# A change to a kernel

A Trainium2 kernel in raw Bass. Each change is traced through the code before it is run; then its result is given, and at the end why.

## The inputs

The reference program's inputs, by name, type and shape:

~~~text
x: float32 [32, 32, 256]
itok_B_0_7: int32 [32]
fside_8xS_0: float32 [8, 32]
L0_cond_weights: float32 [8, 32, 32]
L0_ffn_gate_w: float32 [256, 768]
L0_ffn_up_w: float32 [256, 768]
L0_ffn_down_w: float32 [768, 256]
L0_ffn_gate_scale: float32 [768]
L0_ffn_up_scale: float32 [768]
L0_ffn_down_scale: float32 [256]
~~~

## The kernel

This version passes the check below.

~~~python
from contextlib import ExitStack
import concourse.bass as bass
from concourse import mybir
ALU = mybir.AluOpType
ACT = mybir.ActivationFunctionType
F32 = mybir.dt.float32
F32R = mybir.dt.float32r
I32 = mybir.dt.int32
U32 = mybir.dt.uint32
P = 128
def adaln_ffn(
    nc: bass.Bass,
    x: bass.AP,
    subjects: bass.AP,
    bias: bass.AP,
    cond_w: bass.AP,
    gate_w: bass.AP,
    up_w: bass.AP,
    down_w: bass.AP,
    gate_scale: bass.AP,
    up_scale: bass.AP,
    down_scale: bass.AP,
    out: bass.AP,
):
    B, C, T = x.shape
    N, _, D = cond_w.shape
    HID = gate_w.shape[1]
    J = P // C
    G = B // J
    KC = T // P
    IC = HID // P
    HALVES = 2
    TOK = B * D // HALVES
    GH = G // HALVES
    GU = 2 * KC * P
    WCOL = GU + T
    STEPS = IC * HALVES
    LAG = 2
    assert C == D and TOK == 512 and B * C == G * P
    EXPONENT = 0x7F800000
    HALF_MORE = 0x00400000
    LEAST = 1.5 * 2.0 ** -6
    SHIFT = 2.0 ** (23 - 3)
    x_rows = x.rearrange("(g j) c t -> (j c) g t", j=J)
    out_rows = out.rearrange("(g j) c t -> (j c) g t", j=J)
    cond_rows = cond_w.rearrange("n c d -> c n d")
    gate_rows = gate_w.rearrange("(k p) i -> p k i", p=P)
    up_rows = up_w.rearrange("(k p) i -> p k i", p=P)
    down_rows = down_w.rearrange("(q p) t -> q p t", p=P)
    with ExitStack() as ctx:
        def sb(name, shape, dt=F32):
            return ctx.enter_context(nc.sbuf_tensor(name, shape, dt))
        def ps(name, shape):
            return ctx.enter_context(nc.psum_tensor(name, shape, F32))
        def sem(name):
            return ctx.enter_context(nc.semaphore(name))
        x_sb = sb("x_sb", [P, G, T])
        subj_i = sb("subj_i", [P, B], I32)
        cond_rep = sb("cond_rep", [P, N, D])
        bias_in = sb("bias_in", [64, D])
        bias_hl = sb("bias_hl", [64, D], F32R)
        scale_in = sb("scale_in", [2 * IC, P])
        scale_col = sb("scale_col", [P, 2 * IC])
        down_sc = sb("down_sc", [P, T])
        w_in = sb("w_in", [P, IC, WCOL])
        w_big = sb("w_big", [P, WCOL])
        w_sum = sb("w_sum", [P, WCOL])
        w_q = sb("w_q", [P, IC, WCOL], F32R)
        subj_f = sb("subj_f", [P, B])
        subj_g = sb("subj_g", [P, G])
        iota_n = sb("iota_n", [P, N])
        iota_p = sb("iota_p", [64, 1])
        ident = sb("ident", [2 * IC, 2 * IC])
        ones_f = sb("ones_f", [64, P])
        ones_r = sb("ones_r", [64, P], F32R)
        pick = sb("pick", [P, N, G], U32)
        cond_g = sb("cond_g", [P, G, D])
        cond_bd = sb("cond_bd", [P, G, P])
        bias_tok = sb("bias_tok", [64, B, D], F32R)
        h_hi = sb("h_hi", [P, HALVES, KC, TOK], F32R)
        h_lo = sb("h_lo", [P, HALVES, KC, TOK], F32R)
        silu = sb("silu", [P, 2, TOK])
        fuse = sb("fuse", [P, 2, TOK])
        f_hi = sb("f_hi", [P, LAG + 1, TOK], F32R)
        f_lo = sb("f_lo", [P, LAG + 1, TOK], F32R)
        y_sc = sb("y_sc", [P, G, T])
        res = sb("res", [P, G, T])
        acc = ps("acc", [P, 4, 512])
        gu = ps("gu", [P, 2, 2, 512])
        scale_ps = gu[:, 1, 0, 0:2 * IC]
        subj_in = sem("subj_in")
        cond_in = sem("cond_in")
        bias_ld = sem("bias_ld")
        scale_ld = sem("scale_ld")
        down_sc_ld = sem("down_sc_ld")
        x_ld = [sem(f"x_ld{n}") for n in range(HALVES)]
        gu_ld = [sem(f"gu_ld{i}") for i in range(IC)]
        down_ld = [sem(f"down_ld{i}") for i in range(IC)]
        bias_zeroed = sem("bias_zeroed")
        ident_zeroed = sem("ident_zeroed")
        iota_made = sem("iota_made")
        ident_made = sem("ident_made")
        ones_set = sem("ones_set")
        consts_made = sem("consts_made")
        subj_float = sem("subj_float")
        subj_placed = sem("subj_placed")
        picks_made = sem("picks_made")
        cond_picked = sem("cond_picked")
        cond_placed = sem("cond_placed")
        bias_round = sem("bias_round")
        bias_split = sem("bias_split")
        bias_made = sem("bias_made")
        ones_made = sem("ones_made")
        scale_tp = sem("scale_tp")
        scales_made = sem("scales_made")
        h_made = sem("h_made")
        h_hi_made = sem("h_hi_made")
        h_lo_made = sem("h_lo_made")
        quant_power = sem("quant_power")
        quant_big = sem("quant_big")
        quant_sum = sem("quant_sum")
        quant_done = sem("quant_done")
        gate_made = sem("gate_made")
        up_made = sem("up_made")
        silu_made = sem("silu_made")
        fuse_made = sem("fuse_made")
        f_hi_made = sem("f_hi_made")
        f_lo_made = sem("f_lo_made")
        down_made = sem("down_made")
        y_scaled = sem("y_scaled")
        res_made = sem("res_made")
        stored = sem("stored")
        block = ctx.enter_context(nc.Block())
        @block.sync
        def _(sp):
            sp.dma_start(subj_i[:], subjects.partition_broadcast(P)).then_inc(subj_in, 16)
            for j in range(J):
                sp.dma_start(cond_rep[j * C:(j + 1) * C], cond_rows).then_inc(cond_in, 16)
            sp.dma_start(x_sb[:, 0:GH], x_rows[:, 0:GH]).then_inc(x_ld[0], 16)
            sp.dma_start(x_sb[:, GH:G], x_rows[:, GH:G]).then_inc(x_ld[1], 16)
            for i in range(1, IC):
                cols = slice(i * P, (i + 1) * P)
                for part, rows in ((0, gate_rows), (1, up_rows)):
                    dst = w_in[:, i, part * KC * P:(part + 1) * KC * P].rearrange("p (k c) -> p k c", k=KC)
                    sp.dma_start(dst, rows[:, :, cols]).then_inc(gu_ld[i], 16)
                sp.dma_start(w_in[:, i, GU:WCOL], down_rows[i]).then_inc(down_ld[i], 16)
            for m in range(0, G, 2):
                sp.wait_ge(res_made, m + 2)
                sp.dma_start(out_rows[:, m:m + 2], res[:, m:m + 2]).then_inc(stored, 16)
            sp.wait_ge(stored, 16 * G // 2)
        @block.scalar
        def _(act):
            for part, rows in ((0, gate_rows), (1, up_rows)):
                dst = w_in[:, 0, part * KC * P:(part + 1) * KC * P].rearrange("p (k c) -> p k c", k=KC)
                act.dma_start(dst, rows[:, :, 0:P]).then_inc(gu_ld[0], 16)
            act.wait_ge(bias_zeroed, 1)
            for q in range(2):
                act.dma_start(bias_in[32 * q:32 * q + N], bias).then_inc(bias_ld, 16)
            act.dma_start(scale_in[0:IC], gate_scale.rearrange("(q p) -> q p", p=P)).then_inc(scale_ld, 16)
            act.dma_start(scale_in[IC:2 * IC], up_scale.rearrange("(q p) -> q p", p=P)).then_inc(scale_ld, 16)
            act.dma_start(w_in[:, 0, GU:WCOL], down_rows[0]).then_inc(down_ld[0], 16)
            act.dma_start(down_sc[:], down_scale.partition_broadcast(P)).then_inc(down_sc_ld, 16)
            act.wait_ge(cond_picked, N)
            act.wait_ge(consts_made, 1)
            for j in range(0, 2):
                rows = slice(j * C, (j + 1) * C)
                nc.scalar.copy(cond_bd[rows, :, j * D:(j + 1) * D], cond_g[rows]).then_inc(cond_placed, 1)
            act.wait_ge(scale_tp, 1)
            nc.scalar.copy(scale_col[:], scale_ps).then_inc(scales_made, 1)
            for n in range(HALVES):
                for k in range(KC):
                    act.wait_ge(h_made, KC * n + k + 1)
                    nc.scalar.copy(h_hi[:, n, k], acc[:, KC * n + k]).then_inc(h_hi_made, 1)
            act.wait_ge(scales_made, 1)
            def silu_of(s):
                act.wait_ge(gate_made, s + 1)
                if s >= 2:
                    act.wait_ge(fuse_made, s - 1)
                nc.scalar.activation(silu[:, s % 2], gu[:, s % 2, 0], ACT.Silu,
                                     scale=scale_col[:, s // 2:s // 2 + 1]).then_inc(silu_made, 1)
            def round_of(s):
                act.wait_ge(fuse_made, s + 1)
                if s > LAG:
                    act.wait_ge(down_made, s - LAG)
                nc.scalar.copy(f_hi[:, s % (LAG + 1)], fuse[:, s % 2]).then_inc(f_hi_made, 1)
            for s in range(STEPS):
                silu_of(s)
                if s >= 1:
                    round_of(s - 1)
            round_of(STEPS - 1)
        @block.gpsimd
        def _(pool):
            nc.gpsimd.memset(bias_in[:], 0.0).then_inc(bias_zeroed, 1)
            pool.wait_ge(bias_zeroed, 1)
            nc.gpsimd.iota(iota_n[:], [[1, N]], base=0, channel_multiplier=0,
                           allow_small_or_imprecise_dtypes=True).then_inc(iota_made, 1)
            pool.wait_ge(iota_made, 1)
            for q in range(2):
                nc.gpsimd.iota(iota_p[32 * q:32 * q + 32], [[0, 1]], base=0, channel_multiplier=1,
                               allow_small_or_imprecise_dtypes=True).then_inc(iota_made, 1)
                pool.wait_ge(iota_made, q + 2)
            nc.gpsimd.memset(ident[:], 0.0).then_inc(ident_zeroed, 1)
            pool.wait_ge(ident_zeroed, 1)
            nc.gpsimd.affine_select(out=ident[:], in_=ident[:], compare_op=ALU.not_equal, fill=1.0, base=0,
                                    pattern=[[-1, 2 * IC]], channel_multiplier=1).then_inc(ident_made, 1)
            pool.wait_ge(ident_made, 1)
            nc.gpsimd.memset(ones_f[:], 1.0).then_inc(ones_set, 1)
            pool.wait_ge(ones_set, 1)
            nc.gpsimd.memset(cond_bd[:], 0.0).then_inc(consts_made, 1)
            for m in range(G):
                pool.wait_ge(x_ld[m // GH], 16)
                pool.wait_ge(y_scaled, m + 1)
                nc.gpsimd.tensor_tensor(res[:, m], y_sc[:, m], x_sb[:, m], ALU.add).then_inc(res_made, 1)
        @block.vector
        def _(dve):
            def powers(i, lo, hi):
                nc.vector.tensor_scalar(w_big[:, lo:hi].bitcast(U32), w_in[:, i, lo:hi].bitcast(U32), EXPONENT,
                                        HALF_MORE, ALU.bitwise_and, ALU.bitwise_or).then_inc(quant_power, 1)
            def quantise(i, lo, hi, c, ld):
                dve.wait_ge(ld[i], 32 if ld is gu_ld else 16)
                if c >= 1:
                    dve.wait_ge(quant_done, c)
                powers(i, lo, hi)
                dve.wait_ge(quant_power, c + 1)
                nc.vector.tensor_scalar(w_big[:, lo:hi], w_big[:, lo:hi], LEAST, SHIFT,
                                        ALU.max, ALU.mult).then_inc(quant_big, 1)
                dve.wait_ge(quant_big, c + 1)
                nc.vector.tensor_tensor(w_sum[:, lo:hi], w_in[:, i, lo:hi], w_big[:, lo:hi],
                                        ALU.add).then_inc(quant_sum, 1)
                dve.wait_ge(quant_sum, c + 1)
                nc.vector.tensor_tensor(w_q[:, i, lo:hi], w_sum[:, lo:hi], w_big[:, lo:hi],
                                        ALU.subtract).then_inc(quant_done, 1)
            dve.wait_ge(subj_in, 16)
            nc.vector.tensor_copy(subj_f[:], subj_i[:]).then_inc(subj_float, 1)
            dve.wait_ge(subj_float, 1)
            for j in range(J):
                rows = slice(j * C, (j + 1) * C)
                nc.vector.tensor_copy(subj_g[rows], subj_f[rows].rearrange("p (g j) -> p g j", j=J)[:, :, j]
                                      ).then_inc(subj_placed, 1)
            dve.wait_ge(subj_placed, J)
            dve.wait_ge(consts_made, 1)
            nc.vector.tensor_tensor(pick[:], subj_g[:].unsqueeze(1).to_broadcast([P, N, G]),
                                    iota_n[:].unsqueeze(2).to_broadcast([P, N, G]),
                                    ALU.is_equal).then_inc(picks_made, 1)
            dve.wait_ge(picks_made, 1)
            dve.wait_ge(cond_in, 16 * J)
            for n in range(N):
                data = cond_rep[:, n].unsqueeze(1).to_broadcast([P, G, D])
                if n == 0:
                    nc.vector.tensor_copy(cond_g[:], data).then_inc(cond_picked, 1)
                else:
                    dve.wait_ge(cond_picked, n)
                    nc.vector.copy_predicated(cond_g[:], pick[:, n].unsqueeze(2).to_broadcast([P, G, D]),
                                              data).then_inc(cond_picked, 1)
            dve.wait_ge(cond_picked, N)
            for j in range(2, J):
                rows = slice(j * C, (j + 1) * C)
                nc.vector.tensor_copy(cond_bd[rows, :, j * D:(j + 1) * D], cond_g[rows]).then_inc(cond_placed, 1)
            nc.vector.tensor_copy(ones_r[:], ones_f[:]).then_inc(ones_made, 1)
            dve.wait_ge(bias_ld, 32)
            nc.vector.tensor_copy(bias_hl[:], bias_in[:]).then_inc(bias_round, 1)
            dve.wait_ge(bias_round, 1)
            nc.vector.tensor_tensor(bias_hl[32:64], bias_in[32:64], bias_hl[32:64].bitcast(F32),
                                    ALU.subtract).then_inc(bias_split, 1)
            dve.wait_ge(bias_split, 1)
            nc.vector.scalar_tensor_tensor(
                bias_tok[:], subj_f[0:64].unsqueeze(2).to_broadcast([64, B, D]), iota_p[:],
                bias_hl[:].bitcast(F32).unsqueeze(1).to_broadcast([64, B, D]),
                ALU.is_equal, ALU.mult).then_inc(bias_made, 1)
            quantise(0, 0, GU, 0, gu_ld)
            for n in range(HALVES):
                for k in range(KC):
                    dve.wait_ge(h_hi_made, KC * n + k + 1)
                    nc.vector.tensor_tensor(h_lo[:, n, k], acc[:, KC * n + k], h_hi[:, n, k].bitcast(F32),
                                            ALU.subtract).then_inc(h_lo_made, 1)
            quantise(0, GU, WCOL, 1, down_ld)
            def rest_of(s):
                dve.wait_ge(f_hi_made, s + 1)
                if s > LAG:
                    dve.wait_ge(down_made, s - LAG)
                nc.vector.tensor_tensor(f_lo[:, s % (LAG + 1)], fuse[:, s % 2],
                                        f_hi[:, s % (LAG + 1)].bitcast(F32),
                                        ALU.subtract).then_inc(f_lo_made, 1)
            dve.wait_ge(scales_made, 1)
            c = 2
            for s in range(STEPS):
                i = s // 2 + 1
                if i < IC:
                    if s % 2 == 0:
                        quantise(i, 0, GU, c, gu_ld)
                    else:
                        quantise(i, GU, WCOL, c, down_ld)
                    c += 1
                dve.wait_ge(up_made, s + 1)
                dve.wait_ge(silu_made, s + 1)
                if s >= 2:
                    dve.wait_ge(f_lo_made, s - 1)
                nc.vector.scalar_tensor_tensor(
                    fuse[:, s % 2], gu[:, s % 2, 1], scale_col[:, IC + s // 2:IC + s // 2 + 1], silu[:, s % 2],
                    ALU.mult, ALU.mult).then_inc(fuse_made, 1)
                if s >= 1:
                    rest_of(s - 1)
            rest_of(STEPS - 1)
            dve.wait_ge(down_sc_ld, 16)
            for m in range(G):
                dve.wait_ge(down_made, STEPS - HALVES + m // GH + 1)
                nc.vector.tensor_tensor(y_sc[:, m], acc[:, m // 2, (m % 2) * T:(m % 2 + 1) * T], down_sc[:],
                                        ALU.mult).then_inc(y_scaled, 1)
        @block.tensor
        def _(pe):
            pe.wait_ge(consts_made, 1)
            pe.wait_ge(scale_ld, 32)
            nc.tensor.matmul(scale_ps, scale_in[:], ident[:], start=True, stop=True).then_inc(scale_tp, 1)
            pe.wait_ge(cond_placed, J)
            pe.wait_ge(ones_made, 1)
            pe.wait_ge(bias_made, 1)
            for n in range(HALVES):
                pe.wait_ge(x_ld[n], 16)
                for k in range(KC):
                    bank = acc[:, KC * n + k]
                    for g in range(GH):
                        nc.tensor.matmul(bank[:, g * P:(g + 1) * P], x_sb[:, n * GH + g, k * P:(k + 1) * P],
                                         cond_bd[:, n * GH + g], start=(g == 0), stop=False,
                                         skip_group_check=True)
                    nc.tensor.matmul(bank, ones_r[:], bias_tok[:, n * TOK // D:(n + 1) * TOK // D], start=False,
                                     stop=True, skip_group_check=True).then_inc(h_made, 1)
            def gate_up(s):
                i, n = divmod(s, 2)
                if s >= 2:
                    pe.wait_ge(silu_made, s - 1)
                pe.wait_ge(quant_done, 2 * i + 1 if i else 1)
                for part, made in ((0, gate_made), (1, up_made)):
                    if part == 1 and s >= 2:
                        pe.wait_ge(fuse_made, s - 1)
                    if s == 1 and part == 0:
                        pe.wait_ge(scales_made, 1)
                    for v, (h, h_sem) in enumerate(((h_hi, h_hi_made), (h_lo, h_lo_made))):
                        for k in range(KC):
                            if s < 2 and part == 0:
                                pe.wait_ge(h_sem, KC * n + k + 1)
                            col = (part * KC + k) * P
                            last = nc.tensor.matmul(gu[:, s % 2, part], w_q[:, i, col:col + P], h[:, n, k],
                                                    start=(v == 0 and k == 0), stop=(v == 1 and k == KC - 1))
                    last.then_inc(made, 1)
            def down(s):
                i, n = divmod(s, 2)
                pe.wait_ge(quant_done, 2 * i + 2)
                for v, (f, f_sem) in enumerate(((f_hi, f_hi_made), (f_lo, f_lo_made))):
                    pe.wait_ge(f_sem, s + 1)
                    if s < 2:
                        pe.wait_ge(h_lo_made, KC * (n + 1))
                    for m in range(GH):
                        tile = n * GH + m
                        last = nc.tensor.matmul(acc[:, tile // 2, (tile % 2) * T:(tile % 2 + 1) * T],
                                                f[:, s % (LAG + 1), m * P:(m + 1) * P], w_q[:, i, GU:WCOL],
                                                start=(i == 0 and v == 0 and tile % 2 == 0),
                                                stop=(i == IC - 1 and v == 1), skip_group_check=True)
                last.then_inc(down_made, 1)
            for s in range(STEPS):
                gate_up(s)
                if s >= LAG:
                    down(s - LAG)
            for s in range(STEPS - LAG, STEPS):
                down(s)
_INS = ["x", "itok_B_0_7", "fside_8xS_0", "L0_cond_weights", "L0_ffn_gate_w", "L0_ffn_up_w", "L0_ffn_down_w",
        "L0_ffn_gate_scale", "L0_ffn_up_scale", "L0_ffn_down_scale"]
def kernel(**inputs):
    import numpy as _np
    import concourse.bacc as _bacc
    from concourse import mybir as _mybir
    from concourse.bass_utils import run_bass_kernel_spmd as _run
    nc = _bacc.Bacc("TRN2", target_bir_lowering=False, num_devices=1)
    arrays, args = {}, []
    for name in _INS:
        a = _np.ascontiguousarray(inputs[name])
        arrays[f"in_{name}_dram"] = a
        args.append(nc.dram_tensor(f"in_{name}_dram", a.shape, _mybir.dt.from_np(a.dtype), kind="ExternalInput").ap())
    shape = arrays["in_x_dram"].shape
    args.append(nc.dram_tensor("out_0_dram", shape, _mybir.dt.float32, kind="ExternalOutput").ap())
    adaln_ffn(nc, *args)
    r = _run(nc, [arrays], core_ids=[0])
    return r.results[0]["out_0_dram"]
~~~

## The check

Each version is built for the chip and then run in the instruction-level simulator with its race detector on. The run must end, and the outputs must be finite and agree with the reference within bounds. A version can fail by a data race, a semaphore race, a deadlock, NaN or inf, wrong values, a read of memory that it has not written, or a refusal by the build. The simulator fills memory that was never written with NaN and refuses most reads of bytes that still belong to an earlier tile.

## Change 1, to the kernel above

~~~diff
--- before.py
+++ after.py
@@ -3,6 +3,7 @@
 from concourse import mybir
 ALU = mybir.AluOpType
 ACT = mybir.ActivationFunctionType
+BF16 = mybir.dt.bfloat16
 F32 = mybir.dt.float32
 F32R = mybir.dt.float32r
 I32 = mybir.dt.int32
@@ -36,6 +37,10 @@
     WCOL = GU + T
     STEPS = IC * HALVES
     LAG = 2
+    SLOTS = 4
+    LAST = 2
+    WARM = 8
+    LOADS = ((0, 1), (1, 2), (2, 4), (4, 6))
     assert C == D and TOK == 512 and B * C == G * P
     EXPONENT = 0x7F800000
     HALF_MORE = 0x00400000
@@ -46,7 +51,7 @@
     cond_rows = cond_w.rearrange("n c d -> c n d")
     gate_rows = gate_w.rearrange("(k p) i -> p k i", p=P)
     up_rows = up_w.rearrange("(k p) i -> p k i", p=P)
-    down_rows = down_w.rearrange("(q p) t -> q p t", p=P)
+    down_rows = down_w.rearrange("(q p) t -> p q t", p=P)
     with ExitStack() as ctx:
         def sb(name, shape, dt=F32):
             return ctx.enter_context(nc.sbuf_tensor(name, shape, dt))
@@ -57,59 +62,66 @@
         x_sb = sb("x_sb", [P, G, T])
         subj_i = sb("subj_i", [P, B], I32)
         cond_rep = sb("cond_rep", [P, N, D])
-        bias_in = sb("bias_in", [64, D])
-        bias_hl = sb("bias_hl", [64, D], F32R)
+        bias_in = sb("bias_in", [N, D])
         scale_in = sb("scale_in", [2 * IC, P])
         scale_col = sb("scale_col", [P, 2 * IC])
         down_sc = sb("down_sc", [P, T])
         w_in = sb("w_in", [P, IC, WCOL])
-        w_big = sb("w_big", [P, WCOL])
-        w_sum = sb("w_sum", [P, WCOL])
+        w_big = sb("w_big", [P, IC, WCOL])
         w_q = sb("w_q", [P, IC, WCOL], F32R)
         subj_f = sb("subj_f", [P, B])
         subj_g = sb("subj_g", [P, G])
         iota_n = sb("iota_n", [P, N])
-        iota_p = sb("iota_p", [64, 1])
+        iota_p = sb("iota_p", [N, 1])
+        big_least = sb("big_least", [P, 1])
         ident = sb("ident", [2 * IC, 2 * IC])
-        ones_f = sb("ones_f", [64, P])
-        ones_r = sb("ones_r", [64, P], F32R)
+        warm = sb("warm", [P, TOK], BF16)
+        ones_f = sb("ones_f", [2, P])
+        ones_r = sb("ones_r", [2, P], F32R)
         pick = sb("pick", [P, N, G], U32)
+        pick_b = sb("pick_b", [N, B])
         cond_g = sb("cond_g", [P, G, D])
         cond_bd = sb("cond_bd", [P, G, P])
-        bias_tok = sb("bias_tok", [64, B, D], F32R)
+        bias_b = sb("bias_b", [B, 2, D], F32R)
+        bias_tok = sb("bias_tok", [2, B, D], F32R)
         h_hi = sb("h_hi", [P, HALVES, KC, TOK], F32R)
         h_lo = sb("h_lo", [P, HALVES, KC, TOK], F32R)
         silu = sb("silu", [P, 2, TOK])
-        fuse = sb("fuse", [P, 2, TOK])
-        f_hi = sb("f_hi", [P, LAG + 1, TOK], F32R)
-        f_lo = sb("f_lo", [P, LAG + 1, TOK], F32R)
+        fuse = sb("fuse", [P, SLOTS, TOK])
+        f_hi = sb("f_hi", [P, SLOTS, TOK], F32R)
+        f_lo = sb("f_lo", [P, SLOTS, TOK], F32R)
         y_sc = sb("y_sc", [P, G, T])
         res = sb("res", [P, G, T])
         acc = ps("acc", [P, 4, 512])
         gu = ps("gu", [P, 2, 2, 512])
+        warm_ps = gu[:, 0, 0]
         scale_ps = gu[:, 1, 0, 0:2 * IC]
+        bias_ps = gu[0:B, 1, 1, 0:D]
         subj_in = sem("subj_in")
         cond_in = sem("cond_in")
         bias_ld = sem("bias_ld")
         scale_ld = sem("scale_ld")
         down_sc_ld = sem("down_sc_ld")
         x_ld = [sem(f"x_ld{n}") for n in range(HALVES)]
-        gu_ld = [sem(f"gu_ld{i}") for i in range(IC)]
-        down_ld = [sem(f"down_ld{i}") for i in range(IC)]
-        bias_zeroed = sem("bias_zeroed")
+        gu_ld = [sem(f"gu_ld{i}") for i in range(len(LOADS))]
+        down_ld = [sem(f"down_ld{i}") for i in range(len(LOADS))]
+        warm_set = sem("warm_set")
+        iota_made = sem("iota_made")
         ident_zeroed = sem("ident_zeroed")
-        iota_made = sem("iota_made")
         ident_made = sem("ident_made")
         ones_set = sem("ones_set")
-        consts_made = sem("consts_made")
+        least_set = sem("least_set")
+        bd_zeroed = sem("bd_zeroed")
         subj_float = sem("subj_float")
         subj_placed = sem("subj_placed")
         picks_made = sem("picks_made")
+        bias_pick_made = sem("bias_pick_made")
         cond_picked = sem("cond_picked")
         cond_placed = sem("cond_placed")
-        bias_round = sem("bias_round")
-        bias_split = sem("bias_split")
-        bias_made = sem("bias_made")
+        bias_picked = sem("bias_picked")
+        bias_hi_made = sem("bias_hi_made")
+        bias_lo_made = sem("bias_lo_made")
+        bias_placed = sem("bias_placed")
         ones_made = sem("ones_made")
         scale_tp = sem("scale_tp")
         scales_made = sem("scales_made")
@@ -125,123 +137,159 @@
         silu_made = sem("silu_made")
         fuse_made = sem("fuse_made")
         f_hi_made = sem("f_hi_made")
-        f_lo_made = sem("f_lo_made")
+        f_lo_made = [sem(f"f_lo_made{n}") for n in range(HALVES)]
         down_made = sem("down_made")
+        y_made = sem("y_made")
         y_scaled = sem("y_scaled")
-        res_made = sem("res_made")
+        res_made = [sem(f"res_made{n}") for n in range(2)]
         stored = sem("stored")
         block = ctx.enter_context(nc.Block())
+        def gu_dst(i0, i1, part):
+            return w_in[:, i0:i1, part * KC * P:(part + 1) * KC * P].rearrange("p i (k c) -> p k i c", k=KC)
+        def gu_src(i0, i1, part):
+            return (gate_rows, up_rows)[part][:, :, i0 * P:i1 * P].rearrange("p k (i c) -> p k i c", c=P)
         @block.sync
         def _(sp):
             sp.dma_start(subj_i[:], subjects.partition_broadcast(P)).then_inc(subj_in, 16)
-            for j in range(J):
-                sp.dma_start(cond_rep[j * C:(j + 1) * C], cond_rows).then_inc(cond_in, 16)
             sp.dma_start(x_sb[:, 0:GH], x_rows[:, 0:GH]).then_inc(x_ld[0], 16)
+            for part in range(2):
+                for k in range(KC):
+                    sp.dma_start(gu_dst(0, 1, part)[:, k], gu_src(0, 1, part)[:, k]).then_inc(gu_ld[0], 16)
             sp.dma_start(x_sb[:, GH:G], x_rows[:, GH:G]).then_inc(x_ld[1], 16)
-            for i in range(1, IC):
-                cols = slice(i * P, (i + 1) * P)
-                for part, rows in ((0, gate_rows), (1, up_rows)):
-                    dst = w_in[:, i, part * KC * P:(part + 1) * KC * P].rearrange("p (k c) -> p k c", k=KC)
-                    sp.dma_start(dst, rows[:, :, cols]).then_inc(gu_ld[i], 16)
-                sp.dma_start(w_in[:, i, GU:WCOL], down_rows[i]).then_inc(down_ld[i], 16)
-            for m in range(0, G, 2):
-                sp.wait_ge(res_made, m + 2)
-                sp.dma_start(out_rows[:, m:m + 2], res[:, m:m + 2]).then_inc(stored, 16)
-            sp.wait_ge(stored, 16 * G // 2)
+            for n, (i0, i1) in enumerate(LOADS):
+                if n > 0:
+                    for part in range(2):
+                        for k in range(KC):
+                            sp.dma_start(gu_dst(i0, i1, part)[:, k], gu_src(i0, i1, part)[:, k]
+                                         ).then_inc(gu_ld[n], 16)
+                sp.dma_start(w_in[:, i0:i1, GU:WCOL], down_rows[:, i0:i1]).then_inc(down_ld[n], 16)
+                if n == 0:
+                    sp.wait_ge(bias_hi_made, 1)
+                    sp.wait_ge(bias_lo_made, 1)
+                    for v in range(2):
+                        sp.dma_start(bias_tok[v:v + 1].bitcast(F32), bias_b[:, v].bitcast(F32)).then_inc(bias_placed, 16)
+            for m0, m1 in ((0, GH), (GH, GH + 2), (GH + 2, G)):
+                for n in range(2):
+                    sp.wait_ge(res_made[n], m1 // 2)
+                sp.dma_start(out_rows[:, m0:m1], res[:, m0:m1]).then_inc(stored, 16)
+            sp.wait_ge(stored, 16 * 3)
         @block.scalar
         def _(act):
-            for part, rows in ((0, gate_rows), (1, up_rows)):
-                dst = w_in[:, 0, part * KC * P:(part + 1) * KC * P].rearrange("p (k c) -> p k c", k=KC)
-                act.dma_start(dst, rows[:, :, 0:P]).then_inc(gu_ld[0], 16)
-            act.wait_ge(bias_zeroed, 1)
-            for q in range(2):
-                act.dma_start(bias_in[32 * q:32 * q + N], bias).then_inc(bias_ld, 16)
-            act.dma_start(scale_in[0:IC], gate_scale.rearrange("(q p) -> q p", p=P)).then_inc(scale_ld, 16)
-            act.dma_start(scale_in[IC:2 * IC], up_scale.rearrange("(q p) -> q p", p=P)).then_inc(scale_ld, 16)
-            act.dma_start(w_in[:, 0, GU:WCOL], down_rows[0]).then_inc(down_ld[0], 16)
-            act.dma_start(down_sc[:], down_scale.partition_broadcast(P)).then_inc(down_sc_ld, 16)
+            for j in range(J):
+                act.dma_start(cond_rep[j * C:(j + 1) * C], cond_rows).then_inc(cond_in, 16)
+            def big(i, lo, hi, c):
+                act.wait_ge(quant_power, c + 1)
+                nc.scalar.activation(w_big[:, i, lo:hi], w_big[:, i, lo:hi], ACT.Relu, bias=big_least[:],
+                                     scale=SHIFT).then_inc(quant_big, 1)
+            act.wait_ge(bias_picked, 1)
+            nc.scalar.copy(bias_b[:, 0], bias_ps).then_inc(bias_hi_made, 1)
+            act.wait_ge(scale_tp, 1)
+            nc.scalar.copy(scale_col[:], scale_ps).then_inc(scales_made, 1)
+            act.wait_ge(least_set, 1)
+            big(0, 0, GU, 0)
             act.wait_ge(cond_picked, N)
-            act.wait_ge(consts_made, 1)
+            act.wait_ge(bd_zeroed, 1)
             for j in range(0, 2):
                 rows = slice(j * C, (j + 1) * C)
                 nc.scalar.copy(cond_bd[rows, :, j * D:(j + 1) * D], cond_g[rows]).then_inc(cond_placed, 1)
-            act.wait_ge(scale_tp, 1)
-            nc.scalar.copy(scale_col[:], scale_ps).then_inc(scales_made, 1)
             for n in range(HALVES):
                 for k in range(KC):
                     act.wait_ge(h_made, KC * n + k + 1)
                     nc.scalar.copy(h_hi[:, n, k], acc[:, KC * n + k]).then_inc(h_hi_made, 1)
             act.wait_ge(scales_made, 1)
+            big(0, GU, WCOL, 1)
+            big(1, 0, WCOL, 2)
             def silu_of(s):
                 act.wait_ge(gate_made, s + 1)
                 if s >= 2:
                     act.wait_ge(fuse_made, s - 1)
                 nc.scalar.activation(silu[:, s % 2], gu[:, s % 2, 0], ACT.Silu,
                                      scale=scale_col[:, s // 2:s // 2 + 1]).then_inc(silu_made, 1)
-            def round_of(s):
-                act.wait_ge(fuse_made, s + 1)
-                if s > LAG:
-                    act.wait_ge(down_made, s - LAG)
-                nc.scalar.copy(f_hi[:, s % (LAG + 1)], fuse[:, s % 2]).then_inc(f_hi_made, 1)
+            def round_of(s, cols, count):
+                act.wait_ge(fuse_made, count)
+                if s >= SLOTS:
+                    act.wait_ge(down_made, s - SLOTS + 1)
+                nc.scalar.copy(f_hi[:, s % SLOTS, cols], fuse[:, s % SLOTS, cols]).then_inc(f_hi_made, 1)
             for s in range(STEPS):
                 silu_of(s)
                 if s >= 1:
-                    round_of(s - 1)
-            round_of(STEPS - 1)
+                    round_of(s - 1, slice(0, TOK), s)
+                if s % 2 == 0 and s // 2 + 2 < IC:
+                    big(s // 2 + 2, 0, WCOL, s // 2 + 3)
+            for q in range(LAST):
+                round_of(STEPS - 1, slice(q * TOK // LAST, (q + 1) * TOK // LAST), STEPS + q)
         @block.gpsimd
         def _(pool):
-            nc.gpsimd.memset(bias_in[:], 0.0).then_inc(bias_zeroed, 1)
-            pool.wait_ge(bias_zeroed, 1)
+            pool.dma_start(bias_in[:], bias).then_inc(bias_ld, 16)
+            pool.dma_start(scale_in[0:IC], gate_scale.rearrange("(q p) -> q p", p=P)).then_inc(scale_ld, 16)
+            pool.dma_start(scale_in[IC:2 * IC], up_scale.rearrange("(q p) -> q p", p=P)).then_inc(scale_ld, 16)
+            nc.gpsimd.memset(warm[:], 0.0).then_inc(warm_set, 1)
+            pool.wait_ge(warm_set, 1)
             nc.gpsimd.iota(iota_n[:], [[1, N]], base=0, channel_multiplier=0,
                            allow_small_or_imprecise_dtypes=True).then_inc(iota_made, 1)
             pool.wait_ge(iota_made, 1)
-            for q in range(2):
-                nc.gpsimd.iota(iota_p[32 * q:32 * q + 32], [[0, 1]], base=0, channel_multiplier=1,
-                               allow_small_or_imprecise_dtypes=True).then_inc(iota_made, 1)
-                pool.wait_ge(iota_made, q + 2)
+            nc.gpsimd.iota(iota_p[:], [[0, 1]], base=0, channel_multiplier=1,
+                           allow_small_or_imprecise_dtypes=True).then_inc(iota_made, 1)
+            pool.wait_ge(iota_made, 2)
+            nc.gpsimd.memset(ones_f[:], 1.0).then_inc(ones_set, 1)
+            pool.wait_ge(ones_set, 1)
             nc.gpsimd.memset(ident[:], 0.0).then_inc(ident_zeroed, 1)
             pool.wait_ge(ident_zeroed, 1)
             nc.gpsimd.affine_select(out=ident[:], in_=ident[:], compare_op=ALU.not_equal, fill=1.0, base=0,
                                     pattern=[[-1, 2 * IC]], channel_multiplier=1).then_inc(ident_made, 1)
             pool.wait_ge(ident_made, 1)
-            nc.gpsimd.memset(ones_f[:], 1.0).then_inc(ones_set, 1)
-            pool.wait_ge(ones_set, 1)
-            nc.gpsimd.memset(cond_bd[:], 0.0).then_inc(consts_made, 1)
-            for m in range(G):
+            nc.gpsimd.memset(big_least[:], -LEAST * SHIFT).then_inc(least_set, 1)
+            nc.gpsimd.memset(cond_bd[:], 0.0).then_inc(bd_zeroed, 1)
+            pool.dma_start(down_sc[:], down_scale.partition_broadcast(P)).then_inc(down_sc_ld, 16)
+            for s in range(1, STEPS - 1, 2):
+                pool.wait_ge(f_hi_made, s + 1)
+                if s >= SLOTS:
+                    pool.wait_ge(down_made, s - SLOTS + 1)
+                nc.gpsimd.tensor_tensor(f_lo[:, s % SLOTS], fuse[:, s % SLOTS],
+                                        f_hi[:, s % SLOTS].bitcast(F32),
+                                        ALU.subtract).then_inc(f_lo_made[1], 1)
+            for m in range(1, G, 2):
                 pool.wait_ge(x_ld[m // GH], 16)
                 pool.wait_ge(y_scaled, m + 1)
-                nc.gpsimd.tensor_tensor(res[:, m], y_sc[:, m], x_sb[:, m], ALU.add).then_inc(res_made, 1)
+                nc.gpsimd.tensor_tensor(res[:, m], y_sc[:, m], x_sb[:, m], ALU.add).then_inc(res_made[1], 1)
         @block.vector
         def _(dve):
-            def powers(i, lo, hi):
-                nc.vector.tensor_scalar(w_big[:, lo:hi].bitcast(U32), w_in[:, i, lo:hi].bitcast(U32), EXPONENT,
+            def power(i, lo, hi, n_gu, n_down):
+                n = [n for n, (i0, i1) in enumerate(LOADS) if i0 <= i < i1][0]
+                if n_gu:
+                    dve.wait_ge(gu_ld[n], 16 * 2 * KC)
+                if n_down:
+                    dve.wait_ge(down_ld[n], 16)
+                nc.vector.tensor_scalar(w_big[:, i, lo:hi].bitcast(U32), w_in[:, i, lo:hi].bitcast(U32), EXPONENT,
                                         HALF_MORE, ALU.bitwise_and, ALU.bitwise_or).then_inc(quant_power, 1)
-            def quantise(i, lo, hi, c, ld):
-                dve.wait_ge(ld[i], 32 if ld is gu_ld else 16)
-                if c >= 1:
-                    dve.wait_ge(quant_done, c)
-                powers(i, lo, hi)
-                dve.wait_ge(quant_power, c + 1)
-                nc.vector.tensor_scalar(w_big[:, lo:hi], w_big[:, lo:hi], LEAST, SHIFT,
-                                        ALU.max, ALU.mult).then_inc(quant_big, 1)
+            def add_big(i, lo, hi, c):
                 dve.wait_ge(quant_big, c + 1)
-                nc.vector.tensor_tensor(w_sum[:, lo:hi], w_in[:, i, lo:hi], w_big[:, lo:hi],
-                                        ALU.add).then_inc(quant_sum, 1)
+                nc.vector.scalar_tensor_tensor(w_in[:, i, lo:hi], w_big[:, i, lo:hi], LEAST * SHIFT,
+                                               w_in[:, i, lo:hi], ALU.add, ALU.add).then_inc(quant_sum, 1)
+            def take_big(i, lo, hi, c):
                 dve.wait_ge(quant_sum, c + 1)
-                nc.vector.tensor_tensor(w_q[:, i, lo:hi], w_sum[:, lo:hi], w_big[:, lo:hi],
-                                        ALU.subtract).then_inc(quant_done, 1)
+                nc.vector.scalar_tensor_tensor(w_q[:, i, lo:hi], w_in[:, i, lo:hi], LEAST * SHIFT,
+                                               w_big[:, i, lo:hi], ALU.subtract, ALU.subtract
+                                               ).then_inc(quant_done, 1)
             dve.wait_ge(subj_in, 16)
             nc.vector.tensor_copy(subj_f[:], subj_i[:]).then_inc(subj_float, 1)
+            dve.wait_ge(ones_set, 1)
+            nc.vector.tensor_copy(ones_r[:], ones_f[:]).then_inc(ones_made, 1)
             dve.wait_ge(subj_float, 1)
+            dve.wait_ge(iota_made, 2)
+            nc.vector.tensor_tensor(pick_b[:], subj_f[0:N], iota_p[:].to_broadcast([N, B]),
+                                    ALU.is_equal).then_inc(bias_pick_made, 1)
             for j in range(J):
                 rows = slice(j * C, (j + 1) * C)
                 nc.vector.tensor_copy(subj_g[rows], subj_f[rows].rearrange("p (g j) -> p g j", j=J)[:, :, j]
                                       ).then_inc(subj_placed, 1)
             dve.wait_ge(subj_placed, J)
-            dve.wait_ge(consts_made, 1)
             nc.vector.tensor_tensor(pick[:], subj_g[:].unsqueeze(1).to_broadcast([P, N, G]),
                                     iota_n[:].unsqueeze(2).to_broadcast([P, N, G]),
                                     ALU.is_equal).then_inc(picks_made, 1)
+            dve.wait_ge(bias_hi_made, 1)
+            nc.vector.tensor_tensor(bias_b[:, 1], bias_ps, bias_b[:, 0].bitcast(F32),
+                                    ALU.subtract).then_inc(bias_lo_made, 1)
             dve.wait_ge(picks_made, 1)
             dve.wait_ge(cond_in, 16 * J)
             for n in range(N):
@@ -252,68 +300,91 @@
                     dve.wait_ge(cond_picked, n)
                     nc.vector.copy_predicated(cond_g[:], pick[:, n].unsqueeze(2).to_broadcast([P, G, D]),
                                               data).then_inc(cond_picked, 1)
+                if n == N - 2:
+                    power(0, 0, GU, 1, 0)
+            dve.wait_ge(bd_zeroed, 1)
             dve.wait_ge(cond_picked, N)
             for j in range(2, J):
                 rows = slice(j * C, (j + 1) * C)
                 nc.vector.tensor_copy(cond_bd[rows, :, j * D:(j + 1) * D], cond_g[rows]).then_inc(cond_placed, 1)
-            nc.vector.tensor_copy(ones_r[:], ones_f[:]).then_inc(ones_made, 1)
-            dve.wait_ge(bias_ld, 32)
-            nc.vector.tensor_copy(bias_hl[:], bias_in[:]).then_inc(bias_round, 1)
-            dve.wait_ge(bias_round, 1)
-            nc.vector.tensor_tensor(bias_hl[32:64], bias_in[32:64], bias_hl[32:64].bitcast(F32),
-                                    ALU.subtract).then_inc(bias_split, 1)
-            dve.wait_ge(bias_split, 1)
-            nc.vector.scalar_tensor_tensor(
-                bias_tok[:], subj_f[0:64].unsqueeze(2).to_broadcast([64, B, D]), iota_p[:],
-                bias_hl[:].bitcast(F32).unsqueeze(1).to_broadcast([64, B, D]),
-                ALU.is_equal, ALU.mult).then_inc(bias_made, 1)
-            quantise(0, 0, GU, 0, gu_ld)
+            add_big(0, 0, GU, 0)
+            power(0, GU, WCOL, 0, 1)
+            take_big(0, 0, GU, 0)
+            power(1, 0, WCOL, 1, 1)
             for n in range(HALVES):
                 for k in range(KC):
                     dve.wait_ge(h_hi_made, KC * n + k + 1)
                     nc.vector.tensor_tensor(h_lo[:, n, k], acc[:, KC * n + k], h_hi[:, n, k].bitcast(F32),
                                             ALU.subtract).then_inc(h_lo_made, 1)
-            quantise(0, GU, WCOL, 1, down_ld)
-            def rest_of(s):
-                dve.wait_ge(f_hi_made, s + 1)
-                if s > LAG:
-                    dve.wait_ge(down_made, s - LAG)
-                nc.vector.tensor_tensor(f_lo[:, s % (LAG + 1)], fuse[:, s % 2],
-                                        f_hi[:, s % (LAG + 1)].bitcast(F32),
-                                        ALU.subtract).then_inc(f_lo_made, 1)
+            add_big(0, GU, WCOL, 1)
+            add_big(1, 0, WCOL, 2)
+            take_big(0, GU, WCOL, 1)
+            take_big(1, 0, WCOL, 2)
+            power(2, 0, WCOL, 1, 1)
+            def fuse_of(s, cols):
+                dve.wait_ge(up_made, s + 1)
+                dve.wait_ge(silu_made, s + 1)
+                if s >= SLOTS:
+                    dve.wait_ge(f_lo_made[s % 2], (s - SLOTS) // 2 + 1)
+                nc.vector.scalar_tensor_tensor(
+                    fuse[:, s % SLOTS, cols], gu[:, s % 2, 1, cols], scale_col[:, IC + s // 2:IC + s // 2 + 1],
+                    silu[:, s % 2, cols], ALU.mult, ALU.mult).then_inc(fuse_made, 1)
+            def rest_of(s, cols, count):
+                dve.wait_ge(f_hi_made, count)
+                if s >= SLOTS:
+                    dve.wait_ge(down_made, s - SLOTS + 1)
+                nc.vector.tensor_tensor(f_lo[:, s % SLOTS, cols], fuse[:, s % SLOTS, cols],
+                                        f_hi[:, s % SLOTS, cols].bitcast(F32),
+                                        ALU.subtract).then_inc(f_lo_made[s % 2], 1)
             dve.wait_ge(scales_made, 1)
-            c = 2
-            for s in range(STEPS):
-                i = s // 2 + 1
+            whole = slice(0, TOK)
+            for s in range(STEPS - 1):
+                i = s // 2 + 2
+                fuse_of(s, whole)
                 if i < IC:
                     if s % 2 == 0:
-                        quantise(i, 0, GU, c, gu_ld)
+                        add_big(i, 0, WCOL, i + 1)
+                        if i + 1 < IC:
+                            power(i + 1, 0, WCOL, 1, 1)
                     else:
-                        quantise(i, GU, WCOL, c, down_ld)
-                    c += 1
-                dve.wait_ge(up_made, s + 1)
-                dve.wait_ge(silu_made, s + 1)
-                if s >= 2:
-                    dve.wait_ge(f_lo_made, s - 1)
-                nc.vector.scalar_tensor_tensor(
-                    fuse[:, s % 2], gu[:, s % 2, 1], scale_col[:, IC + s // 2:IC + s // 2 + 1], silu[:, s % 2],
-                    ALU.mult, ALU.mult).then_inc(fuse_made, 1)
-                if s >= 1:
-                    rest_of(s - 1)
-            rest_of(STEPS - 1)
+                        take_big(i, 0, WCOL, i + 1)
+                if s % 2 == 1:
+                    rest_of(s - 1, whole, s)
+            pieces = [slice(q * TOK // LAST, (q + 1) * TOK // LAST) for q in range(LAST)]
+            fuse_of(STEPS - 1, pieces[0])
+            rest_of(STEPS - 2, whole, STEPS - 1)
+            for q in range(1, LAST):
+                fuse_of(STEPS - 1, pieces[q])
+            for q in range(LAST):
+                rest_of(STEPS - 1, pieces[q], STEPS + q)
             dve.wait_ge(down_sc_ld, 16)
+            for n in range(HALVES):
+                dve.wait_ge(x_ld[n], 16)
             for m in range(G):
-                dve.wait_ge(down_made, STEPS - HALVES + m // GH + 1)
+                if m < GH:
+                    dve.wait_ge(down_made, STEPS - 1)
+                else:
+                    dve.wait_ge(y_made, m - GH + 1)
                 nc.vector.tensor_tensor(y_sc[:, m], acc[:, m // 2, (m % 2) * T:(m % 2 + 1) * T], down_sc[:],
                                         ALU.mult).then_inc(y_scaled, 1)
+                if m % 2 == 1:
+                    dve.wait_ge(y_scaled, m)
+                    nc.vector.tensor_tensor(res[:, m - 1], y_sc[:, m - 1], x_sb[:, m - 1],
+                                            ALU.add).then_inc(res_made[0], 1)
         @block.tensor
         def _(pe):
-            pe.wait_ge(consts_made, 1)
+            pe.wait_ge(warm_set, 1)
+            for _ in range(WARM):
+                nc.tensor.matmul(warm_ps, warm[:, 0:P], warm[:], start=True, stop=True)
+            pe.wait_ge(bias_pick_made, 1)
+            pe.wait_ge(bias_ld, 16)
+            nc.tensor.matmul(bias_ps, pick_b[:], bias_in[:], start=True, stop=True).then_inc(bias_picked, 1)
+            pe.wait_ge(ident_made, 1)
             pe.wait_ge(scale_ld, 32)
             nc.tensor.matmul(scale_ps, scale_in[:], ident[:], start=True, stop=True).then_inc(scale_tp, 1)
+            for _ in range(WARM):
+                nc.tensor.matmul(warm_ps, warm[:, 0:P], warm[:], start=True, stop=True)
             pe.wait_ge(cond_placed, J)
-            pe.wait_ge(ones_made, 1)
-            pe.wait_ge(bias_made, 1)
             for n in range(HALVES):
                 pe.wait_ge(x_ld[n], 16)
                 for k in range(KC):
@@ -322,18 +393,23 @@
                         nc.tensor.matmul(bank[:, g * P:(g + 1) * P], x_sb[:, n * GH + g, k * P:(k + 1) * P],
                                          cond_bd[:, n * GH + g], start=(g == 0), stop=False,
                                          skip_group_check=True)
+                    if n == 0 and k == 0:
+                        pe.wait_ge(ones_made, 1)
+                        pe.wait_ge(bias_placed, 32)
                     nc.tensor.matmul(bank, ones_r[:], bias_tok[:, n * TOK // D:(n + 1) * TOK // D], start=False,
                                      stop=True, skip_group_check=True).then_inc(h_made, 1)
             def gate_up(s):
                 i, n = divmod(s, 2)
                 if s >= 2:
                     pe.wait_ge(silu_made, s - 1)
-                pe.wait_ge(quant_done, 2 * i + 1 if i else 1)
+                pe.wait_ge(quant_done, i + 2 if i else 1)
                 for part, made in ((0, gate_made), (1, up_made)):
                     if part == 1 and s >= 2:
                         pe.wait_ge(fuse_made, s - 1)
                     if s == 1 and part == 0:
                         pe.wait_ge(scales_made, 1)
+                    if s == 1 and part == 1:
+                        pe.wait_ge(bias_lo_made, 1)
                     for v, (h, h_sem) in enumerate(((h_hi, h_hi_made), (h_lo, h_lo_made))):
                         for k in range(KC):
                             if s < 2 and part == 0:
@@ -342,26 +418,37 @@
                             last = nc.tensor.matmul(gu[:, s % 2, part], w_q[:, i, col:col + P], h[:, n, k],
                                                     start=(v == 0 and k == 0), stop=(v == 1 and k == KC - 1))
                     last.then_inc(made, 1)
+            def down_tile(s, v, m):
+                i, n = divmod(s, 2)
+                tile = n * GH + m
+                return nc.tensor.matmul(acc[:, tile // 2, (tile % 2) * T:(tile % 2 + 1) * T],
+                                        (f_hi, f_lo)[v][:, s % SLOTS, m * P:(m + 1) * P], w_q[:, i, GU:WCOL],
+                                        start=(i == 0 and v == 0 and tile % 2 == 0),
+                                        stop=(i == IC - 1 and v == 1), skip_group_check=True)
             def down(s):
                 i, n = divmod(s, 2)
-                pe.wait_ge(quant_done, 2 * i + 2)
-                for v, (f, f_sem) in enumerate(((f_hi, f_hi_made), (f_lo, f_lo_made))):
-                    pe.wait_ge(f_sem, s + 1)
-                    if s < 2:
-                        pe.wait_ge(h_lo_made, KC * (n + 1))
-                    for m in range(GH):
-                        tile = n * GH + m
-                        last = nc.tensor.matmul(acc[:, tile // 2, (tile % 2) * T:(tile % 2 + 1) * T],
-                                                f[:, s % (LAG + 1), m * P:(m + 1) * P], w_q[:, i, GU:WCOL],
-                                                start=(i == 0 and v == 0 and tile % 2 == 0),
-                                                stop=(i == IC - 1 and v == 1), skip_group_check=True)
+                pe.wait_ge(quant_done, i + 2)
+                if s < 2:
+                    pe.wait_ge(h_lo_made, KC * (n + 1))
+                pe.wait_ge(f_hi_made, s + 1)
+                for m in range(GH):
+                    down_tile(s, 0, m)
+                pe.wait_ge(f_lo_made[n], s // 2 + 1)
+                for m in range(GH):
+                    last = down_tile(s, 1, m)
                 last.then_inc(down_made, 1)
             for s in range(STEPS):
                 gate_up(s)
                 if s >= LAG:
                     down(s - LAG)
-            for s in range(STEPS - LAG, STEPS):
-                down(s)
+            down(STEPS - 2)
+            for q in range(LAST):
+                pe.wait_ge(f_hi_made, STEPS + q)
+                for m in range(q * GH // LAST, (q + 1) * GH // LAST):
+                    down_tile(STEPS - 1, 0, m)
+                pe.wait_ge(f_lo_made[1], STEPS // 2 + q)
+                for m in range(q * GH // LAST, (q + 1) * GH // LAST):
+                    down_tile(STEPS - 1, 1, m).then_inc(y_made, 1)
 _INS = ["x", "itok_B_0_7", "fside_8xS_0", "L0_cond_weights", "L0_ffn_gate_w", "L0_ffn_up_w", "L0_ffn_down_w",
         "L0_ffn_gate_scale", "L0_ffn_up_scale", "L0_ffn_down_scale"]
 def kernel(**inputs):
~~~

### Trace

1. The diff, hunk by hunk.
 - Constants: `SLOTS = 4`, `LAST = 2`, `WARM = 8`, `LOADS`. `down_rows` becomes `p q t`.
 - Buffers: `w_big` gains an `IC` axis and `w_sum` goes. `fuse`, `f_hi` and `f_lo` get 4 slots. New: `warm`, `pick_b`, `bias_b`, `big_least`. `bias_tok` and `ones_r` shrink to 2 partitions.
 - PSUM: `warm_ps` in gu bank (0,0), `scale_ps` in (1,0), `bias_ps` in (1,1).
 - Semaphores: `f_lo_made` and `res_made` become pairs; `y_made`, `least_set`, `bd_zeroed` and the bias semaphores are new.
 - SP: loads grouped by `LOADS`, bias DMAs, three stores.
 - ACT: `cond_rep` loads, `big` by Relu, a split last round.
 - Pool: small loads, constants, odd `f_lo`, odd `res`.
 - DVE: bias pick, split quantisation, split last step, even `res`.
 - PE: warm-up, bias matmul, `down_tile`, split last down.

2. Sizes. `B * D = 1024` and `B * C == G * P` give G = 8, GH = 4. The four acc banks over two halves give KC = 2, T = 256, GU = 512, WCOL = 768. `LOADS` ends at 6, so IC = 6 and STEPS = 12. The cond copies `range(0, 2)` and `range(2, J)` suit J = 4, hence C = 32 and B = 32. `w_big` grows by 15 KiB and `w_sum` returns 3 KiB; against about 208 KiB usable there is ample room.

3. Bias path. `pick_b` [N,B] times `bias_in` [N,D] yields [B,D] in `bias_ps`. PE waits `bias_pick_made` and `bias_ld`. ACT writes `bias_b[:, 0]`, and DVE subtracts after `bias_hi_made`. SP waits both, then moves each [32,32] plane to one row [1,32,32]; element counts agree (1024). Whether the builder objects to the differing ranks or to an F32 view feeding an F32R operand is not printed. PE waits `bias_placed` ≥ 32, the full total of two DMAs. Bank (1,1) is reused in `gate_up(1)` part 1 after `bias_lo_made`; bank (1,0) after `scales_made`. Both close.

4. Does the new quantisation still round the same? Relu gives SHIFT·max(x − LEAST, 0), where x = 1.5·2^e. DVE adds LEAST·SHIFT = 1.5·2^14, recovering the old big value, then adds w. `take_big` subtracts the same constant first; the sum lies on a grid that divides that constant, so the difference is exact at ordinary weight magnitudes, and subtracting `w_big` leaves the rounded weight. ACT waits `least_set` before the bias is first read.

5. Quantisation counts. `power` runs in order c = 0, 1, 2, 3, then `power(3)` at s = 0 is c = 4. ACT's `big(s // 2 + 2, ..., s // 2 + 3)` gives c = 3 at s = 0 and c = 6 at s = 6. `add_big(2, ..., 3)` waits `quant_big` ≥ 4, supplied by ACT after `silu_of(0)`. `take_big` reaches 3 before the loop, 4 at s = 1, 7 at s = 7. PE's `i + 2` asks 3 for i = 1 and 7 for i = 5. No cycle appears: at s = 2 ACT does silu 2, round 1, big 3, while DVE has already done fuse 1 and next needs silu 2.

6. Slots. `fuse_of(4)` overwrites slot 0 and waits `f_lo_made[0]` ≥ 1. `fuse_of(11)` overwrites slot 3 (s = 7) and waits `f_lo_made[1]` ≥ 4, which is Pool's s = 1, 3, 5, 7. `round_of(11)` waits `down_made` ≥ 8, so `down(7)` has finished with slot 3. These close.

7. Who increments `f_lo_made[1]`? Pool does for `range(1, STEPS - 1, 2)`: s = 1, 3, 5, 7, 9, five increments. DVE does in `rest_of(STEPS - 1, pieces[q], STEPS + q)` through `f_lo_made[s % 2]`, s = 11: two more. PE waits 5 in `down(9)`, then 6 and 7 at the tail. Can DVE's first increment precede Pool's fifth?
 - DVE's `rest_of(11, pieces[0], 12)` waits `f_hi_made` ≥ 12 and `down_made` ≥ 8.
 - `f_hi_made` 12 comes from ACT after `fuse_made` ≥ 12 and `down_made` ≥ 8.
 - `fuse_of(11)` needs `up_made` ≥ 12, from `gate_up(11)`, which PE issues before `down(9)`, and `f_lo_made[1]` ≥ 4.
 - `down_made` 8 means `down(7)` ended, needing only Pool's fourth increment.
 - DVE's earlier `rest_of(10)` waits `f_hi_made` ≥ 11 and `down_made` ≥ 7.
 None of these depends on Pool's s = 9.

8. Consequence. Pool's s = 9 waits `f_hi_made` ≥ 10 and `down_made` ≥ 6, then runs alone. If it lags, Pool's four plus DVE's first make 5, and `pe.wait_ge(f_lo_made[n], s // 2 + 1)` in `down(9)` passes while `f_lo` slot 1 is still being written. The Trainium skill says the engines are independent processors tied only by semaphores, so nothing else orders the two. Contrast `cond_placed`, also fed by two engines: its only wait is for the full total J. Here 5 and 6 are partial totals over unordered increments. The suspicion stands as a semaphore race.

9. Tail PSUM. For q = 0, PE's low loop writes tiles 4 and 5, each with `.then_inc(y_made, 1)`. Both lie in `acc[:, 2]`. DVE at m = 4 waits `y_made` ≥ 1 and reads columns 0:256 of bank 2, while PE may still write tile 5, columns 256:512 of the same bank. The Trainium skill's PSUM page says engines on one bank and quadrant collide even at disjoint columns. The next pair does the same in bank 3. This is a second fault, met later. Tiles 0 to 3 are safe: `down_made` ≥ 11 covers `down(10)`, and PE is then in banks 2 and 3.

10. Remaining places. The stores wait both `res_made` at 2, 3 and 4, matching m1 of 4, 6 and 8. Even `res` waits `y_scaled` ≥ m before reading `y_sc[:, m - 1]`. The warm matmuls share bank (0,0) with `gate_up(0)` on PE only, in program order, and nobody reads them. `cond_bd` copies on both engines wait `bd_zeroed`.

11. Weighing. The graph has no deadlock, and the arithmetic holds. The first fault in execution is `f_lo_made[1]`, whose threshold 5 in `down(9)` can be met by Pool's fifth or DVE's first increment; the missing order is structural, though an early Pool gives right values. The bank 2 overlap comes after it. The forecast is a semaphore race, with the bank conflict as runner-up.

Verdict before the run: it fails with a semaphore race (chance of passing: 10 in 100).

### Result

The version failed with a semaphore race.

~~~text
SemaphoreRace: DVE (I-403) increments semaphore 148:f_lo_made1 from 5 to 6 and is not ordered after PE (I-730)'s wait for it >= 5, which can be met by Pool (I-230) (incremented it to 5) and also by this update: on hardware the wait may pass after either.
~~~

## Trying a fix

Steps 7 and 8 found it: semaphore 148, `f_lo_made1`; I-730 is the wait in `down(9)`, I-230 Pool's fifth increment, I-403 DVE's first in the tail. DVE's tail needs its own semaphore. Step 9's `y_made` wait must cover both tiles of a bank, too.

~~~diff
--- before.py
+++ after.py
@@ -139,4 +139,5 @@
         f_hi_made = sem("f_hi_made")
         f_lo_made = [sem(f"f_lo_made{n}") for n in range(HALVES)]
+        f_lo_last = sem("f_lo_last")
         down_made = sem("down_made")
         y_made = sem("y_made")
@@ -336,5 +337,5 @@
                 nc.vector.tensor_tensor(f_lo[:, s % SLOTS, cols], fuse[:, s % SLOTS, cols],
                                         f_hi[:, s % SLOTS, cols].bitcast(F32),
-                                        ALU.subtract).then_inc(f_lo_made[s % 2], 1)
+                                        ALU.subtract).then_inc(f_lo_last if s == STEPS - 1 else f_lo_made[s % 2], 1)
             dve.wait_ge(scales_made, 1)
             whole = slice(0, TOK)
@@ -365,5 +366,5 @@
                     dve.wait_ge(down_made, STEPS - 1)
                 else:
-                    dve.wait_ge(y_made, m - GH + 1)
+                    dve.wait_ge(y_made, (m - GH) // 2 * 2 + 2)
                 nc.vector.tensor_tensor(y_sc[:, m], acc[:, m // 2, (m % 2) * T:(m % 2 + 1) * T], down_sc[:],
                                         ALU.mult).then_inc(y_scaled, 1)
@@ -447,5 +448,5 @@
                 for m in range(q * GH // LAST, (q + 1) * GH // LAST):
                     down_tile(STEPS - 1, 0, m)
-                pe.wait_ge(f_lo_made[1], STEPS // 2 + q)
+                pe.wait_ge(f_lo_last, q + 1)
                 for m in range(q * GH // LAST, (q + 1) * GH // LAST):
                     down_tile(STEPS - 1, 1, m).then_inc(y_made, 1)
~~~

`f_lo_made[1]` now counts only Pool's five increments, and `f_lo_last` only DVE's two, which PE awaits as 1 and 2. `y_made` is awaited as 2 for bank 2 and 4 for bank 3; DVE issues both last remainders before those waits, so no cycle arises. One semaphore is added. The remaining risk is a fault that the race hid, perhaps in the bias transfers or the rounding. Chance of passing: 85 in 100.

The patched version passed the check.

The run confirms that both changes build, end and give values within bounds; the patched version was not run on a chip. `f_lo_last` cures the race and gives up nothing of the split last step. A semaphore of its own is not the only cure: a DVE wait for `f_lo_made[1]` ≥ 5 before the tail increments would order them after Pool's five, but would hold DVE there for Pool. The `y_made` hunk gives up an overlap: DVE no longer multiplies tile 4 or 6 while PE finishes the next tile of that bank. No run tested that hunk alone, so the bank conflict remains argued, not shown.

## Why change 1 failed

The rule behind the message: an increment that a wait did not count, and that could also meet it, must be ordered after the wait or after the increments that the wait counted. DVE's tail increment had neither order.

Before the change DVE alone incremented the single `f_lo_made`, so no second engine's count could stand in for its own.

A chip can be harmed: the Trainium skill's architecture page ties engines together only by semaphores, so a late Pool would let PE read slot 1 of `f_lo` stale (not run).

The trace in hindsight. Step 7 decided it by listing what DVE's s = 11 increment depends on and finding Pool's s = 9 absent; step 8 drew the threshold 5 from that. The runs settle step 3's doubt about the build, since the failing version's instructions executed and the patched version passed. Step 2 infers J from loop bounds, KC from the four `acc` banks and IC from `LOADS`, and step 4 assumes weight magnitudes that are not printed.

Step 9's second fault, DVE reading bank 2 while PE may write tile 5 there, is sound by the PSUM page, but no printed run reports it. The patched version removes it.

To carry over. When a second engine comes to increment a semaphore, list every incrementer, any special last step included. For each wait, check that every increment it does not count is ordered after the wait or after the increments it counts.
